# A change to a kernel

A Trainium2 kernel in raw Bass. Each change is traced through the code before it is run; then its result is given, and at the end why.

## The inputs

From the reference program:

~~~python
kernel_name = 'mk_xattn_seq_d4_seqx_r8_4fb54e'
~~~

The reference program's inputs, by name, type and shape:

~~~text
x: float32 [16, 128, 256]
ctx_2048: float32 [16, 128, 256]
mask_BxS2_ik0: int32 [16, 128]
mask_1x1xSxS2_fc1: float32 [1, 1, 128, 128]
mask_Bx1xSxS2_ff1: float32 [16, 1, 128, 128]
L0_xattn_Wq: float32 [16, 128]
L0_xattn_bq: float32 [16]
L0_xattn_Wk: float32 [16, 128]
L0_xattn_bk: float32 [16]
L0_xattn_Wv: float32 [128, 128]
L0_xattn_bv: float32 [128]
L1_xattn_q_w: float32 [256, 256]
L1_xattn_q_b: float32 [256]
L1_xattn_kv_w: float32 [256, 512]
L1_xattn_kv_b: float32 [512]
L1_xattn_out_w: float32 [256, 256]
L1_xattn_out_b: float32 [256]
L1_xattn_postnorm_w: float32 [256]
L1_xattn_mlp_w1: float32 [256, 1024]
L1_xattn_mlp_b1: float32 [1024]
L1_xattn_mlp_w2: float32 [1024, 256]
L1_xattn_mlp_b2: float32 [256]
L2_xattn_ln1_scale: float32 [256]
L2_xattn_ln1_offset: float32 [256]
L2_xattn_wq1: float32 [256, 2048]
L2_xattn_bq1: float32 [2048]
L2_xattn_wk1: float32 [256, 2048]
L2_xattn_bk1: float32 [2048]
L2_xattn_wv1: float32 [256, 2048]
L2_xattn_bv1: float32 [2048]
L2_xattn_wo1: float32 [2048, 256]
L2_xattn_bo1: float32 [256]
L2_xattn_bias_k1: float32 [1, 1, 16, 128]
L2_xattn_bias_v1: float32 [1, 1, 16, 128]
L2_xattn_ln2_scale: float32 [256]
L2_xattn_ln2_offset: float32 [256]
L2_xattn_wq2: float32 [256, 2048]
L2_xattn_bq2: float32 [2048]
L2_xattn_wk2: float32 [256, 2048]
L2_xattn_bk2: float32 [2048]
L2_xattn_wv2: float32 [256, 2048]
L2_xattn_bv2: float32 [2048]
L2_xattn_wo2: float32 [2048, 256]
L2_xattn_bo2: float32 [256]
L2_xattn_bias_k2: float32 [1, 1, 16, 128]
L2_xattn_bias_v2: float32 [1, 1, 16, 128]
L2_xattn_ln_mlp_scale: float32 [256]
L2_xattn_ln_mlp_offset: float32 [256]
L2_xattn_w_fc1: float32 [256, 1024]
L2_xattn_b_fc1: float32 [1024]
L2_xattn_w_fc2: float32 [1024, 256]
L2_xattn_b_fc2: float32 [256]
L3_xattn_ln1_s: float32 [256]
L3_xattn_ln1_b: float32 [256]
L3_xattn_w_qkv: float32 [256, 768]
L3_xattn_b_qkv: float32 [768]
L3_xattn_w_ao: float32 [256, 256]
L3_xattn_b_ao: float32 [256]
L3_xattn_ln2_s: float32 [256]
L3_xattn_ln2_b: float32 [256]
L3_xattn_w_q: float32 [256, 256]
L3_xattn_b_q: float32 [256]
L3_xattn_w_kv: float32 [256, 512]
L3_xattn_b_kv: float32 [512]
L3_xattn_w_co: float32 [256, 256]
L3_xattn_b_co: float32 [256]
L3_xattn_ln3_s: float32 [256]
L3_xattn_ln3_b: float32 [256]
L3_xattn_w1: float32 [256, 1024]
L3_xattn_b1: float32 [1024]
L3_xattn_w2: float32 [1024, 256]
L3_xattn_b2: float32 [256]
~~~

## The kernel

This version passes the check below. Parts that the changes do not touch are left out, as marked.

~~~python
from contextlib import ExitStack
import concourse.bass as bass
from concourse import mybir
F32 = mybir.dt.float32
F32R = mybir.dt.float32r
I32 = mybir.dt.int32
ALU = mybir.AluOpType
ACT = mybir.ActivationFunctionType
AX = mybir.AxisListType
P = 128
B, S, D = 16, 128, 256
DC = D // P
GB = 4
G = B // GB
T = GB * S
D0 = 16
NH, DH = 16, 16
HPT = P // DH
QH = 4
H2, K2 = 16, 128
HG = 4
# ... lines 22 to 35 left out
    def __init__(self, t, full=None, empty=None):
        self.t, self.full, self.empty = t, full, empty
# ... lines 38 to 40 left out
        self.slot, self.t, self.n, self.before = slot, slot.t, slot.uses, slot.freed
class Ring:
# ... lines 43 to 46 left out
    def spare(self):
        return not self.full()
# ... lines 49 to 52 left out
        slot = self.slots[self.n % len(self.slots)]
        self.n += 1
        use = Use(slot)
        slot.taken, slot.uses = True, slot.uses + 1
# ... lines 57 to 75 left out
class Plan:
    def __init__(self, nc, ctx):
        self.nc, self.ctx = nc, ctx
        self.order, self.place, self.counts, self.sems, self.use, self.info = [], {}, {}, {}, {}, {}
    def emit(self, stage, *key, **info):
        n = self.counts.get(stage, 0)
        self.counts[stage] = n + 1
        assert (stage, *key) not in self.place, (stage, key)
        self.place[(stage, *key)] = n + 1
        self.order.append((stage, key))
        self.info[(stage, *key)] = info
    def sem(self, name):
        if name not in self.sems:
            self.sems[name] = self.ctx.enter_context(self.nc.semaphore(name.replace(".", "_").replace(":", "_")))
        return self.sems[name]
    def done(self, name, *key):
        stage = name.split(".")[1].split(":")[0]
        return self.sem(name), self.place[(stage, *key)]
    def event(self, ev):
        if ev is None:
            return None, 0
        if ev[0] == "full":
            u = self.use[ev[1:]]
            return u.slot.full, u.fill
        if ev[0] == "empty":
            u = self.use[ev[1:]]
            return u.slot.empty, u.n + 1
        if ev[0] == "dma":
            return self.sem(ev[1]), ev[2]
        return self.done(*ev)
    def bank(self, ring, *key):
        u = self.use[key] = ring.take()
        if key[0] not in ("acc", "side"):
            u.slot.fills += 1
            u.fill = u.slot.fills
    def slot(self, ring, *key):
        self.use[key] = ring.take()
    def free(self, *key, by=None):
        slot = self.use[key].slot
        slot.taken, slot.freed = False, by
    def until(self, ring):
        for _ in range(1000):
            if not ring.full():
                return
            yield
        raise AssertionError("two chains of stages wait for each other's buffers")
class Queue:
    def __init__(self, eng):
        self.eng, self.made = eng, {}
    def wait_ge(self, sem, value):
        if value > 0 and self.made.get(sem.name, 0) < value:
            self.eng.wait_ge(sem, value)
            self.made[sem.name] = value
def f32(ap):
    return ap.bitcast(F32)
def matmul_split(e, out, st, mv, start, stop, check=True):
    passes = [(st[0], mv[0]), (st[0], mv[1]), (st[1], mv[0])]
    for i, (a, b) in enumerate(passes):
        ins = e.matmul(out, a, b, start=start and i == 0, stop=stop and i == 2, skip_group_check=not check)
    return ins
PHASES = ("l0", "l1", "l2a", "l2m", "l3")
class Kernel:
    def __init__(self, nc, ctx, a, out):
        self.nc, self.ctx, self.a, self.out = nc, ctx, a, out
        self.pl = Plan(nc, ctx)
        self.norms, self.mlps, self.outs, self.nas, self.wts = {}, {}, {}, {}, {}
        self.x_done, self.dma_n = [None] * G, {}
    def sb(self, name, shape, dt=F32, scope=None):
        return (scope or self.ctx).enter_context(self.nc.sbuf_tensor(name, shape, dt))
    def ring(self, name, n, shape, dt=F32, scope=None):
        return Ring([Slot(self.sb(f"{name}{i}", shape, dt, scope)) for i in range(n)])
    def banks(self, *ids):
        return Ring([self.bank_slots[i] for i in ids])
    def cols(self, name):
        at = 0
        for n, c in COLUMNS.items():
            if n == name:
                return self.columns[:, at:at + c]
            at += c
        raise KeyError(name)
# ... lines 156 to 158 left out
    def load_weight(self, name, src, engine, view=None):
        pl, w = self.pl, self.wts[name]
# ... lines 161 to 174 left out
    def norm(self, u, g, src, src_done, gain, shift, rms, eps, dst, after=None):
        pl = self.pl
# ... lines 177 to 215 left out
        pl = self.pl
# ... lines 217 to 254 left out
    def project_cols(self, p, w, off, src, src_done, bias, dst, dst_key):
        pl = self.pl
        for j in range(DC):
            yield from pl.until(self.misc)
            pl.bank(self.misc, "cols", p, j)
            pl.emit("cols", p, j, w=w, off=off, src=src, src_done=src_done, bias=bias, dst=dst, dst_key=dst_key)
            pl.free("cols", p, j)
            yield
        return ("empty", "cols", p, DC - 1)
    def project_rows(self, p, w, off, src, src_done, dst_key):
        pl = self.pl
        for h in range(2):
            yield from pl.until(self.misc)
            pl.bank(self.misc, "rows", p, h)
            pl.emit("rows", p, h, w=w, off=off, src=src, src_done=src_done, dst_key=dst_key)
# ... lines 270 to 275 stand in the diff
        pl.slot(self.qm, "qm", t, qd)
        pl.emit("mq_dve" if qd == 0 else "mq_pool", t, qd)
        if qd == NH // QH - 1:
            pl.free("qT", t, by=("pool.mq_pool", t, qd))
    def narrow_attention(self, t, nsrc, q_done, k_done, project_v, mask, after_scores=None):
        pl = self.pl
        na = self.nas[t]
        masked = mask is not None
# ... lines 284 to 287 left out
        na.update(nsrc=nsrc, q_done=q_done, k_done=k_done, mask=mask)
        items = [(qd, b) for qd in range(NH // QH) for b in range(GB)]
        N = len(items)
        na["items"] = items
        made = {0}
        at_exp, at_tr, at_values = (1, 2, 4) if masked else (0, 1, 2)
        for step in range(N + at_values + 1):
            if masked and 0 <= step - at_exp < N:
# ... lines 296 to 311 stand in the diff
                        after_scores(("full", "scores", t, step, nsrc - 1))
                if masked:
                    pl.emit("mask_mul", t, step)
                else:
                    pl.emit("exps", t, step)
                for s in range(nsrc):
                    pl.free("scores", t, step, s)
            yield
            if step == 1:
                na["v"] = yield from project_v
            if 0 <= step - at_values < N:
                n = step - at_values
# ... lines 324 to 330 stand in the diff
                n = step - at_tr
                pl.emit("row_sums", t, n)
                pl.free("smax", t, n, by=("dve.row_sums", t, n))
                pl.slot(self.probT, "probT", t, n)
                for s in range(nsrc):
                    yield from pl.until(self.tr)
                    pl.bank(self.tr, "prob_tr", t, n, s)
                    pl.emit("prob_tr", t, n, s)
# ... lines 339 to 350 left out
        pl = self.pl
# ... lines 352 to 370 left out
    def norm_tiles(self, name, scope):
        return dict(st=self.sb(name + "_st", [P, GB, 6], F32, scope), mv=self.sb(name + "_mv", [P, GB, 2], F32, scope),
                    rs=self.sb(name + "_rs", [P, 5, GB], F32, scope))
    def plan(self):
        nc, a, pl = self.nc, self.a, self.pl
        self.x_tok = self.sb("x_tok", [P, B, D])
# ... lines 377 to 382 stand in the diff
        tiles += [self.ctx.enter_context(nc.psum_tensor(f"ps_{i}", [P, 512], F32))[:] for i in range(2, 8)]
        self.bank_slots = [Slot(t, pl.sem(f"pe.bank_full:{i}"), pl.sem(f"any.bank_empty:{i}")) for i, t in enumerate(tiles)]
        pl.emit("const")
        for phase in (self.plan_l0_l1, self.plan_l2_attention, self.plan_l2_mlp, self.plan_l3):
            with ExitStack() as scope:
# ... lines 388 to 390 left out
    def plan_l0_l1(self, scope):
        pl, a = self.pl, self.a
        self.phase = "l01"
        sb = lambda n, s, dt=F32: self.sb(n, s, dt, scope)
        self.wqT, self.wkT, self.wvT = (sb(n, [P, m]) for n, m in (("wqT", D0), ("wkT", D0), ("wvT", P)))
        self.bq0, self.bk0, self.bv0 = sb("bq0", [D0, 1]), sb("bk0", [D0, 1]), sb("bv0", [P, 1])
        for n, k, m in (("l1_wq", DC, D), ("l1_wo", DC, D), ("l1_w1", DC, F), ("l1_w2", FC, D)):
            self.wts[n] = dict(t=sb(n, [P, 2, k, m], F32R))
        self.wkv = sb("l1_wkv", [P, 2, 2, DC, D], F32R)
        self.wts["l1_wk"], self.wts["l1_wv"] = dict(t=self.wkv[:, 0]), dict(t=self.wkv[:, 1])
        self.l1_ob, self.l1_b2 = sb("l1_ob", [P, D]), sb("l1_b2", [P, D])
        self.ones = sb("ones_row", [1, P], F32R)
        pl.emit("l0_loads")
        with ExitStack() as l0_scope:
            self.plan_l0(l0_scope)
        self.barrier("l1")
        self.plan_l1(scope)
        self.barrier("l2a")
    def plan_l0(self, scope):
        pl, a = self.pl, self.a
# ... lines 411 to 415 left out
        scores, tr, acc, misc = self.banks(0, 1), self.banks(2, 3), self.banks(4, 5), self.banks(6, 7)
# ... lines 417 to 467 left out
        for step in range(B + 3):
# ... lines 469 to 473 left out
            if step > 0:
                next(w, None)
        run(w)
    def common(self, scope, name, nsrc, prob, probT):
        self.work = self.ring(name + "_work", 3, [P, GB * D], F32, scope)
# ... lines 479 to 485 stand in the diff
        self.rsum = self.ring(name + "_rsum", 2, [P, GB, NH], F32, scope)
        self.wide = self.ring(name + "_wide", 2, [P, 2, DC, T], F32R, scope)
        self.scores, self.tr, self.acc, self.side = self.banks(0, 1), self.banks(2, 3), self.banks(4, 5), self.banks(6, 7)
        self.misc = self.tr
    def plan_l1(self, scope):
# ... lines 491 to 503 stand in the diff
            yield from pl.until(self.wide)
            pl.slot(self.wide, "xs", t)
            for c in range(DC):
                yield from pl.until(self.tr)
                pl.bank(self.tr, "l1_xT", g, c)
                pl.emit("l1_xT", g, c, x_done=self.x_done[g])
                pl.free("l1_xT", g, c)
                yield
            xs_done = ("empty", "l1_xT", g, DC - 1)
            yield from pl.until(mask_i)
            pl.slot(mask_i, "mask_i", g)
            yield from pl.until(keys)
            pl.slot(keys, "keys", g)
            pl.emit("l1_mask_load", g)
            yield from pl.until(kT)
# ... lines 519 to 532 stand in the diff
            vs = []
            for i, (src, done) in enumerate(((("ctx", g), None), (("xs", t), begun[g][0]))):
                yield from pl.until(vv[i])
                pl.slot(vv[i], "vv", t, i)
                done = yield from self.project_rows(("l1_v", g, i), "l1_wv", 0, src, done, ("vv", t, i))
                vs.append((("vv", t, i), done))
            pl.free("xs", t, by=("full", "rows", ("l1_v", g, 1), 1))
# ... lines 540 to 566 left out
    def plan_l2_attention(self, scope):
        pl, a = self.pl, self.a
        self.phase = "l2a"
        sb = lambda n, s, dt=F32: self.sb(n, s, dt, scope)
# ... lines 571 to 618 left out
        items = [(at, hg, g, h) for at in range(2) for hg in range(H2 // HG) for g in range(G) for h in range(HG)]
        self.items = items
        N = len(items)
# ... lines 622 to 651 left out
        def scores(n):
# ... lines 653 to 716 left out
        for step in range(N + 3):
# ... lines 718 to 736 left out
        pl, a = self.pl, self.a
# ... lines 738 to 749 left out
        self.tr, self.side, self.misc = self.banks(2, 3), self.banks(4, 5, 0, 1), self.banks(6, 7)
# ... lines 751 to 768 left out
    def plan_l3(self, scope):
        pl, a = self.pl, self.a
        self.phase = "l3"
        sb = lambda n, s, dt=F32: self.sb(n, s, dt, scope)
        cols = {n: self.cols("L3_xattn_" + n)
# ... lines 774 to 780 left out
        qT = self.ring("l3_qT", 1, [P, DC, GB, S], F32, scope)
        kT = self.ring("l3_kT", 2, [P, DC, GB, 1, S], F32, scope)
# ... lines 783 to 801 left out
        def begin(g):
# ... lines 803 to 809 left out
            qd = yield from self.project_cols(("l3_q1", g), "l3_w_qkv", 0, hs, hd, cols["b_qkv"][:, 0:2], None, ("qT", t))
# ... lines 811 to 813 left out
        def attention1(g):
            t, hs = ("l3a", g), ("hs", ("l3n", 1, g))
            hd, qd, kd = begun[t]
# ... lines 817 to 822 left out
            mask = {"mul": lambda b: self.mask1[:, 0, :], "add": lambda b: self.mask1[:, 1, :], "ready": ("dve.l3_mask1",)}
            yield from self.narrow_attention(t, 1, qd, kd, project_v(), mask)
        def middle(g):
# ... lines 826 to 840 left out
            qd = yield from self.project_cols(("l3_q2", g), "l3_w_q", 0, ("hs", u), hd, cols["b_q"], None, ("qT", t))
# ... lines 842 to 845 left out
        def attention2(g):
            t = ("l3b", g)
            qd, kd = begun[t]
# ... lines 849 to 854 left out
            mask = {"mul": lambda b: ms[:, 0, b, :], "add": lambda b: ms[:, 1, b, :], "ready": ("pool.l3_mask2", g)}
# ... lines 856 to 873 left out
    def halves(self, src):
        if src[0] == "ctx":
            return self.ctxT[:, :, :, src[1] * T:(src[1] + 1) * T]
        return self.pl.use[src].t[:]
# ... lines 878 to 889 left out
    def sync_program(self, e):
        pl, a, q = self.pl, self.a, Queue(e)
        sem, use = pl.sem, pl.use
        def const():
            e.dma_start(self.columns[:], a["columns"]).then_inc(sem("sp.columns"), 16)
        def l0_loads():
            for t, s in ((self.wqT, a["L0_WqT"]), (self.wkT, a["L0_WkT"]), (self.wvT, a["L0_WvT"]),
                         (self.bq0, a["L0_xattn_bq"].unsqueeze(1)), (self.bk0, a["L0_xattn_bk"].unsqueeze(1)),
                         (self.bv0, a["L0_xattn_bv"].unsqueeze(1))):
                e.dma_start(t[:], s).then_inc(sem("sp.l0_small"), 16)
            for t, n in ((self.l1_ob, "L1_xattn_out_b"), (self.l1_b2, "L1_xattn_mlp_b2")):
                e.dma_start(t[:], a[n].partition_broadcast(P)).then_inc(sem("sp.l1_bias"), 16)
        def load_group(g):
            gb = slice(g * GB, (g + 1) * GB)
            e.dma_start(self.x_tok[:, gb, :], a["x"][gb].rearrange("b s d -> s b d")).then_inc(sem(f"sp.x{g}"), 16)
            u = use["ctx_tok", g]
            q.wait_ge(*pl.event(u.before))
            e.dma_start(u.t[:], a["ctx_2048"][gb].rearrange("b s d -> s b d")).then_inc(sem(f"sp.ctx{g}"), 16)
        def w(stage, name, c0):
            f, u = pl.info[stage, name, c0], use["staging", name, c0]
            q.wait_ge(*pl.event(u.before))
            e.dma_start(u.t[:, 0:f["m"] * f["n"]].rearrange("p (c n) -> p c n", c=f["m"]),
                        f["src"][c0 * P:(c0 + f["m"]) * P, :].rearrange("(c p) n -> p c n", p=P)).then_inc(
                            sem(f["landed"][1]), 16)
        def w_kv_load():
            u = use["staging", "l1_wkv"]
            q.wait_ge(*pl.event(u.before))
            e.dma_start(u.t[:].rearrange("p (c n) -> p c n", c=DC),
                        a["L1_xattn_kv_w"].rearrange("(c p) n -> p c n", p=P)).then_inc(
                            sem(pl.info["w_kv_load",]["landed"][1]), 16)
        def l1_mask_load(g):
            u = use["mask_i", g]
            q.wait_ge(*pl.event(u.before))
            e.dma_start(u.t[:], a["mask_BxS2_ik0"][g * GB:(g + 1) * GB].unsqueeze(0)).then_inc(sem("sp.l1_mask"), 16)
        def l2_loads():
            for i in range(2):
                e.dma_start(self.l2_bo[i][:], a[f"L2_xattn_bo{i + 1}"].partition_broadcast(P)).then_inc(sem("sp.l2_bias"), 16)
        def l2_w_load(k, at, hg):
            u, n = use["l2_staging", k, at, hg], str(at + 1)
            q.wait_ge(*pl.event(u.before))
            if k == "wo":
                src = a["L2_xattn_wo" + n][hg * HG * K2:(hg + 1) * HG * K2, :].rearrange("(c p) n -> p c n", p=P)
                dst = u.t[:].rearrange("p (c n) -> p c n", c=HG)
            else:
                src = a[f"L2_xattn_{k}{n}"].rearrange("(c p) n -> p c n", p=P)[:, :, hg * HG * K2:(hg + 1) * HG * K2]
                dst = u.t[:].rearrange("p (c n) -> p c n", c=DC)
            e.dma_start(dst, src).then_inc(sem(pl.info["l2_w_load", k, at, hg]["landed"][1]), 16)
        def l2m_loads():
            e.dma_start(self.l2m_b2[:], a["L2_xattn_b_fc2"].partition_broadcast(P)).then_inc(sem("sp.l2m_bias"), 16)
        def l3_loads():
            for n, t in self.l3_rows.items():
                e.dma_start(t[:], a["L3_xattn_" + n].partition_broadcast(P)).then_inc(sem("sp.l3_bias"), 16)
            e.dma_start(self.mask1[:, 0, :], a["mask_1x1xSxS2_fc1"][0, 0]).then_inc(sem("sp.l3_mask1"), 16)
        def l3_mask2_load(g):
            u = use["mask2", g]
            q.wait_ge(*pl.event(u.before))
            e.dma_start(u.t[:, 0], a["mask_Bx1xSxS2_ff1"][g * GB:(g + 1) * GB, 0].rearrange("b s t -> s b t")).then_inc(
                sem(pl.info["l3_mask2_load", g]["landed"][1]), 16)
        def store(g):
            q.wait_ge(*pl.event(pl.info["store", g]["after"]))
            gb = slice(g * GB, (g + 1) * GB)
            e.dma_start(self.out[gb].rearrange("b s d -> s b d"), self.x_tok[:, gb, :]).then_inc(sem("sp.store"), 16)
        stages = dict(const=const, l0_loads=l0_loads, load_group=load_group, w_kv_load=w_kv_load,
# ... lines 953 to 959 left out
        q.wait_ge(sem("sp.store"), 16 * G)
        e.nop()
    def gpsimd_program(self, e):
        pl, q = self.pl, Queue(e)
        sem, use = pl.sem, pl.use
        def const():
            e.memset(self.ident[:], 0.0).then_inc(sem("pool.const:z"), 1)
            e.memset(self.head_mask[:], 1.0).then_inc(sem("pool.const:z"), 1)
            q.wait_ge(sem("pool.const:z"), 2)
            e.affine_select(out=self.ident[:], in_=self.ident[:], compare_op=ALU.not_equal, fill=1.0, base=0,
                            pattern=[[-1, P]], channel_multiplier=1).then_inc(sem("pool.const:i"), 1)
            e.affine_select(out=self.head_mask[:], in_=self.head_mask[:], compare_op=ALU.is_ge, fill=0.0, base=0,
                            pattern=[[-DH, HPT]], channel_multiplier=1).then_inc(sem("pool.const:m"), 1)
            q.wait_ge(sem("pool.const:m"), 1)
            e.affine_select(out=self.head_mask[:], in_=self.head_mask[:], compare_op=ALU.is_ge, fill=0.0, base=DH - 1,
                            pattern=[[DH, HPT]], channel_multiplier=-1).then_inc(sem("pool.const"), 1)
        def l0_scores(b):
            pr, mx = use["prob", b].t, use["mx", b].t
            q.wait_ge(*pl.done("dve.l0_scores:r", b))
            e.tensor_tensor(pr[:], pr[:], mx[:, 2, :].unsqueeze(2).to_broadcast([P, 2, D]), ALU.mult).then_inc(
                sem("pool.l0_scores"), 1)
        def w_pool(name, c0):
# ... lines 982 to 986 left out
            e.tensor_scalar(hi, st, 1.0, 1.0, ALU.mult, ALU.mult).then_inc(sem("pool.w_pool:hi"), 1)
# ... lines 988 to 1015 left out
            e.tensor_tensor(x, x, f["bias"][:].unsqueeze(1).to_broadcast([P, GB, D]), ALU.add).then_inc(sem("pool.x_bias"), 1)
        def mq_pool(t, qd):
            self.masked_queries(q, e, "pool.mq_pool", t, qd)
        def mask_mul(t, n):
            mask = self.nas[t]["mask"]
# ... lines 1021 to 1023 left out
            e.tensor_tensor(pr[:, :, 0, :], pr[:, :, 0, :], mask["add"](b).unsqueeze(1).to_broadcast([P, QH, S]),
                            ALU.add).then_inc(sem("pool.mask_mul"), 1)
# ... lines 1026 to 1051 left out
        stages = dict(const=const, l0_scores=l0_scores, w_pool=w_pool, w_kv=w_kv, l2_w=l2_w, x_bias=x_bias, mq_pool=mq_pool,
# ... lines 1053 to 1057 left out
    def masked_queries(self, q, e, name, t, qd):
        pl = self.pl
        qm, qT = pl.use["qm", t, qd], pl.use["qT", t].t
        q.wait_ge(*pl.event(self.nas[t]["q_done"]))
        q.wait_ge(pl.sem("pool.const"), 1)
        q.wait_ge(*pl.event(qm.before))
# ... lines 1064 to 1068 left out
    def scalar_program(self, e):
        pl, q = self.pl, Queue(e)
        sem, use = pl.sem, pl.use
        def const():
            q.wait_ge(sem("sp.columns"), 16)
        def l0_project(b):
# ... lines 1075 to 1078 left out
            e.activation(qk.t[:, 1, :], bk.t[0:D0, D:2 * D], ACT.Identity, bias=self.bk0[:, 0:1]).then_inc(bk.slot.empty, 1)
# ... lines 1080 to 1082 left out
            q.wait_ge(*pl.done("dve.l0_project:v", b))
            e.activation(self.ctxT[:, 0, :, h], bv.t[:, 2 * P:4 * P].rearrange("p (c n) -> p c n", c=2), ACT.Copy).then_inc(
                sem("act.l0_project"), 1)
        def l0_scores(b):
            bk, pr, mx = use["l0_scores", b], use["prob", b], use["mx", b].t
            q.wait_ge(*pl.done("dve.l0_scores:m", b))
# ... lines 1089 to 1093 left out
        def l1_xT(g, c):
            bk, xs = use["l1_xT", g, c], use["xs", ("l1", g)]
            q.wait_ge(*pl.event(("full", "l1_xT", g, c)))
            q.wait_ge(*pl.event(xs.before))
            e.activation(xs.t[:, 0, c, :], bk.t, ACT.Copy).then_inc(sem("act.l1_xT"), 1)
# ... lines 1099 to 1102 left out
        def norm_tr(u, c):
            nm, bk, tmp = self.norms[u], use["norm_tr", u, c], use["ntmp", u]
            q.wait_ge(*pl.event(("full", "norm_tr", u, c)))
            q.wait_ge(*pl.event(tmp.before))
            e.activation(tmp.t[:].rearrange("p (c t) -> p c t", c=DC)[:, c, :], bk.t, ACT.Identity,
                         scale=nm["gain"][:, c:c + 1], bias=nm["shift"][:, c:c + 1] if nm["shift"] is not None else 0.0
                         ).then_inc(bk.slot.empty, 1)
        def mlp_gelu(m, pair):
            hid = use["hid", m, pair].t
            q.wait_ge(*pl.event(("empty", "mlp_up", m, 2 * pair + 1)))
            q.wait_ge(*pl.event(("empty", "mlp_up", m, 2 * pair)))
            e.activation(hid[:], hid[:], self.mlps[m]["func"]).then_inc(sem("act.mlp_gelu"), 1)
        def cols(p, j):
            f, bk = pl.info["cols", p, j], use["cols", p, j]
            dst = use[f["dst_key"]]
            out = dst.t[:, j] if f["dst"] is None else dst.t[:, j, :, f["dst"], :]
            q.wait_ge(*pl.event(("full", "cols", p, j)))
# ... lines 1120 to 1125 stand in the diff
            scale = float(DH) ** -0.5 if masked else 1.0 / DH
            view = self.ps_pair[:].rearrange("p k (h t) -> p (k h) t", h=512 // (nsrc * S))
            q.wait_ge(*pl.done("dve.mexps:m" if masked else "dve.exps:m", t, n))
            q.wait_ge(*pl.event(pr.before))
            for i in range(QH):
                src = pr.t[:, i, 0, :] if masked else view[:, i, :]
                ins = e.activation(pr.t[:, i].rearrange("p s t -> p (s t)"), src, ACT.Exp, bias=mx[:, 1, i:i + 1],
                                   scale=scale, accum_out=mx[:, 2, i:i + 1])
                if not masked and i % 2:
                    ins.then_inc(use["scores", t, n, i // 2].slot.empty, 1)
            if masked:
                ins.then_inc(sem("act.mexps"), 1)
        def prob_tr(t, n, s):
# ... lines 1139 to 1141 left out
            q.wait_ge(*pl.event(("full", "prob_tr", t, n, s)))
            q.wait_ge(*pl.event(pt.before))
            e.activation(pt.t[:, s, :, :], bk.t.rearrange("p (h t) -> p h t", h=QH), ACT.Copy).then_inc(bk.slot.empty, 1)
        def ao_tr(t, c):
            bk, aoT = use["ao_tr", t, c], use["aoT", t]
            q.wait_ge(*pl.event(("full", "ao_tr", t, c)))
            q.wait_ge(*pl.event(aoT.before))
            e.activation(aoT.t[:, 0, c, :], bk.t, ACT.Identity, bias=self.outs[t]["bv"][:, c:c + 1]).then_inc(
                sem("act.ao_tr"), 1)
        def l2_q(n):
            at, hg, g, h = self.items[n]
            bk, qt, hd = use["l2_q", n], use["l2_qT", n], hg * HG + h
            q.wait_ge(*pl.event(("full", "l2_q", n)))
            q.wait_ge(*pl.event(qt.before))
            e.activation(qt.t[:], bk.t, ACT.Identity, bias=self.cols(f"L2_xattn_bq{at + 1}")[:, hd:hd + 1]).then_inc(
                bk.slot.empty, 1)
        def l2_k(n):
# ... lines 1159 to 1162 left out
            e.activation(kt.t[:, :, 0:S], bk.t.rearrange("p (b t) -> p b t", b=GB), ACT.Identity,
                         bias=self.cols(f"L2_xattn_bk{at + 1}")[:, hd:hd + 1]).then_inc(bk.slot.empty, 1)
        def l2_scores(n):
            pr, mx = use["l2_prob", n], use["l2_mx", n].t
            banks = [use["l2_scores", n, i] for i in range(2)]
# ... lines 1168 to 1170 left out
            for b in range(GB):
                ins = e.activation(pr.t[:, b, 0:S + 1], banks[b // 2].t[:, (b % 2) * (S + 2):(b % 2) * (S + 2) + S + 1],
                                   ACT.Exp, bias=mx[:, 1, b:b + 1], scale=float(K2) ** -0.5, accum_out=mx[:, 2, b:b + 1])
                if b % 2:
                    ins.then_inc(banks[b // 2].slot.empty, 1)
        def l2_values(n):
# ... lines 1177 to 1179 left out
            q.wait_ge(*pl.event(ao.before))
            e.activation(ao.t[:, 0, :], bk.t, ACT.Identity, bias=self.cols(f"L2_xattn_bv{at + 1}")[:, hd:hd + 1]).then_inc(
                sem("act.l2_values"), 1)
        def l2_pbT(at, g):
            bk, pt = use["l2_pbT", at, g], use["pbT", at, g]
            q.wait_ge(*pl.event(("full", "l2_pbT", at, g)))
# ... lines 1186 to 1192 stand in the diff
            if stage in stages:
                stages[stage](*key)
# ... lines 1195 to 1200 stand in the diff
        def l0_project(b):
            bv, v = use["l0_v", b], use["v", b]
            h = slice(b * S, (b + 1) * S)
            q.wait_ge(*pl.event(("full", "l0_v", b)))
            q.wait_ge(*pl.event(v.before))
            e.tensor_copy(v.t[:].rearrange("p c n -> p (c n)"), bv.t[:, 0:2 * P]).then_inc(sem("dve.l0_project:v"), 1)
            hi, lo = self.ctxT[:, 0, :, h], self.ctxT[:, 1, :, h]
            q.wait_ge(*pl.done("act.l0_project", b))
            e.tensor_tensor(lo, bv.t[:, 2 * P:4 * P].rearrange("p (c n) -> p c n", c=2), f32(hi), ALU.subtract).then_inc(
                bv.slot.empty, 1)
        def l0_scores(b):
            bk, mx = use["l0_scores", b], use["mx", b]
            q.wait_ge(*pl.event(("full", "l0_scores", b)))
            q.wait_ge(*pl.event(mx.before))
            e.tensor_reduce(mx.t[:, 0, :], bk.t.rearrange("p (c n) -> p c n", c=2), AX.X, ALU.max, negate=True).then_inc(
                sem("dve.l0_scores:m"), 1)
            q.wait_ge(*pl.event(("empty", "l0_scores", b)))
            e.reciprocal(mx.t[:, 2, :], mx.t[:, 1, :]).then_inc(sem("dve.l0_scores:r"), 1)
        def l0_values(b):
# ... lines 1220 to 1223 left out
        def l0_out(b):
            bk, x = use["l0_out", b], self.x_tok[:, b, :]
            q.wait_ge(*pl.event(("full", "l0_out", b)))
            e.scalar_tensor_tensor(out=x, in0=bk.t[:, 0:D], scalar=self.bv0[:, 0:1], in1=x, op0=ALU.add,
                                   op1=ALU.add).then_inc(bk.slot.empty, 1)
        def w_dve(name, c0):
# ... lines 1230 to 1234 left out
            e.tensor_copy(hi, st).then_inc(sem("dve.w_dve:hi"), 1)
            q.wait_ge(*pl.done("dve.w_dve:hi", name, c0))
            e.tensor_tensor(lo, st, f32(hi), ALU.subtract).then_inc(sem("dve.w_dve"), 1)
        def l1_xT(g, c):
            bk, xs = use["l1_xT", g, c], use["xs", ("l1", g)].t
            q.wait_ge(*pl.done("act.l1_xT", g, c))
            e.tensor_tensor(xs[:, 1, c, :], bk.t, f32(xs[:, 0, c, :]), ALU.subtract).then_inc(bk.slot.empty, 1)
        def l1_key_mask(g):
            mi, ky = use["mask_i", g].t, use["keys", g]
            q.wait_ge(sem("sp.l1_mask"), 16 * pl.place["l1_mask_load", g])
            q.wait_ge(*pl.event(ky.before))
            e.tensor_scalar(ky.t[:], mi[:], 0.0, NEG, ALU.is_equal, ALU.mult).then_inc(sem("dve.l1_key_mask"), 1)
        def l1_y(g, i):
# ... lines 1248 to 1251 left out
            e.tensor_tensor(y, y, bk.t.rearrange("p (b d) -> p b d", b=2), ALU.add).then_inc(bk.slot.empty, 1)
        def norm_stats(u, half):
            nm = self.norms[u]
            st = nm["st"]["st"]
            q.wait_ge(*pl.event(nm["src_done"]))
# ... lines 1257 to 1279 left out
        def norm_xn(u, half):
# ... lines 1281 to 1289 left out
            for b in (2 * half, 2 * half + 1):
                dst = xn.t[:].rearrange("p (b d) -> p b d", b=GB)[:, b, :]
# ... lines 1292 to 1296 left out
        def norm_split(u, c):
            nm = self.norms[u]
            tmp = use["ntmp", u].t[:].rearrange("p (c t) -> p c t", c=DC)[:, c, :]
            dst = use[nm["dst"]]
# ... lines 1301 to 1317 left out
        def mlp_up(m, k):
# ... lines 1319 to 1321 left out
            e.tensor_scalar(hid.t[:, (k % 2) * T:(k % 2 + 1) * T], bk.t, f["b1"][:, k:k + 1], None, ALU.add).then_inc(
                bk.slot.empty, 1)
# ... lines 1324 to 1330 left out
        def rows(p, h):
            f, bk = pl.info["rows", p, h], use["rows", p, h]
            dst = use[f["dst_key"]]
# ... lines 1334 to 1336 left out
        def mq_dve(t, qd):
            self.masked_queries(q, e, "dve.mq_dve", t, qd)
        def mask_mul(t, n):
            mask, bk, pr = self.nas[t]["mask"], use["scores", t, n, 0], use["prob", t, n]
# ... lines 1341 to 1346 left out
        def exps(t, n):
            na, pr, mx = self.nas[t], use["prob", t, n].t, use["smax", t, n]
            masked, nsrc = na["mask"] is not None, na["nsrc"]
            scale = float(DH) ** -0.5 if masked else 1.0 / DH
            stage = "dve.mexps" if masked else "dve.exps"
            q.wait_ge(*pl.event(mx.before))
            if masked:
                q.wait_ge(*pl.done("pool.mask_mul", t, n))
                src = pr[:, :, 0, :]
            else:
                for s in range(nsrc):
                    q.wait_ge(*pl.event(("full", "scores", t, n, s)))
                src = self.ps_pair[:].rearrange("p k (h t) -> p (k h) t", h=512 // (nsrc * S))
# ... lines 1360 to 1362 left out
        def row_sums(t, n):
            qd, b = self.nas[t]["items"][n]
# ... lines 1365 to 1368 left out
        def prob_tr(t, n, s):
# ... lines 1370 to 1375 left out
        def ao_norm(t):
            N = len(self.nas[t]["items"])
# ... lines 1378 to 1388 left out
        def ao_tr(t, c):
            bk, aoT = use["ao_tr", t, c], use["aoT", t].t
            q.wait_ge(*pl.done("act.ao_tr", t, c))
            e.scalar_tensor_tensor(out=aoT[:, 1, c, :], in0=bk.t, scalar=self.outs[t]["bv"][:, c:c + 1],
                                   in1=f32(aoT[:, 0, c, :]), op0=ALU.add, op1=ALU.subtract).then_inc(bk.slot.empty, 1)
# ... lines 1394 to 1398 left out
        def l2_scores(n):
# ... lines 1400 to 1408 left out
            e.tensor_scalar(mx.t[:, 1, :], mx.t[:, 0, :], -(float(K2) ** -0.5), None, ALU.mult).then_inc(
# ... lines 1410 to 1420 left out
        def l2_values(n):
# ... lines 1422 to 1424 left out
            e.scalar_tensor_tensor(out=ao[:, 1, :], in0=bk.t, scalar=self.cols(f"L2_xattn_bv{at + 1}")[:, hd:hd + 1],
                                   in1=f32(ao[:, 0, :]), op0=ALU.add, op1=ALU.subtract).then_inc(bk.slot.empty, 1)
        def l2_bw(at, hg):
            bk, n = use["l2_bw", at, hg], str(at + 1)
            if hg == 0:
                q.wait_ge(sem("sp.columns"), 16)
# ... lines 1431 to 1443 left out
            else:
                q.wait_ge(*pl.event(("empty", "l2_bw", at, hg - 1)))
                e.tensor_tensor(self.BW[:], self.BW[:], bk.t[0:H2, 0:D], ALU.add).then_inc(bk.slot.empty, 1)
        def l3_mask1():
            q.wait_ge(sem("sp.l3_mask1"), 16)
# ... lines 1449 to 1455 stand in the diff
                      ao_norm=ao_norm, ao_tr=ao_tr, l2_v=l2_v, l2_scores=l2_scores, l2_norm=l2_norm, l2_tr=l2_tr,
                      l2_values=l2_values, l2_bw=l2_bw, l3_mask1=l3_mask1, phase=lambda name: self.phase_start(q, e, name))
        for stage, key in pl.order:
            if stage in stages:
                stages[stage](*key)
    def tensor_program(self, e):
        pl, q = self.pl, Queue(e)
        sem, use = pl.sem, pl.use
        def fill(*key):
            u = use[key]
            q.wait_ge(u.slot.empty, u.n)
            return u
        def const():
            q.wait_ge(sem("pool.const:i"), 1)
        def l0_project(b):
            g = b // GB
            x1, x2 = self.x_tok[:, b, :], use["ctx_tok", g].t[:, b % GB, :]
            q.wait_ge(sem("sp.l0_small"), 96)
            q.wait_ge(sem(f"sp.x{g}"), 16)
            q.wait_ge(sem(f"sp.ctx{g}"), 16)
# ... lines 1476 to 1484 left out
        def l0_scores(b):
# ... lines 1486 to 1491 left out
        def l0_values(b):
            pr = use["prob", b].t
            q.wait_ge(*pl.done("pool.l0_scores", b))
# ... lines 1495 to 1499 left out
        def l0_out(b):
            v, pt = use["v", b].t, use["probT", b].t
            q.wait_ge(*pl.event(("empty", "l0_tr", b)))
            q.wait_ge(*pl.done("dve.l0_project:v", b))
# ... lines 1504 to 1507 left out
        def l1_xT(g, c):
            q.wait_ge(*pl.event(pl.info["l1_xT", g, c]["x_done"]))
# ... lines 1510 to 1513 left out
        def norm_tr(u, c):
# ... lines 1515 to 1520 left out
        def mlp_up(m, k):
# ... lines 1522 to 1530 left out
        def mlp_down(m, k):
# ... lines 1532 to 1535 left out
            banks = [fill("side", m, i) for i in range(2)]
# ... lines 1537 to 1540 left out
            ins.then_inc(sem("pe.mlp_down"), 1)
        def cols(p, j):
            f = pl.info["cols", p, j]
            w, src = self.wts[f["w"]], self.halves(f["src"])
            q.wait_ge(*pl.event(w["done"]))
            q.wait_ge(*pl.event(f["src_done"]))
            bk = fill("cols", p, j)
            for c in range(DC):
# ... lines 1549 to 1554 stand in the diff
            q.wait_ge(*pl.event(w["done"]))
            q.wait_ge(*pl.event(f["src_done"]))
            bk = fill("rows", p, h)
            for b in (2 * h, 2 * h + 1):
                for c in range(DC):
                    ins = matmul_split(e, bk.t[:, (b % 2) * D:(b % 2 + 1) * D],
                                       [src[:, s, c, b * S:(b + 1) * S] for s in (0, 1)],
                                       [w["t"][:, s, c, f["off"]:f["off"] + D] for s in (0, 1)], c == 0, c == DC - 1)
# ... lines 1563 to 1591 stand in the diff
            bk = fill("prob_tr", t, n, s)
            for i in range(QH):
                ins = e.transpose(bk.t[:, i * S:(i + 1) * S], pr[:, i, s, :], self.ident[:])
            ins.then_inc(bk.slot.full, 1)
        def values(t, n):
            na = self.nas[t]
            (qd, b), nsrc, pt = na["items"][n], na["nsrc"], use["probT", t, n].t
            for s in range(nsrc):
                q.wait_ge(*pl.event(("empty", "prob_tr", t, n, s)))
# ... lines 1601 to 1610 left out
        def ao_tr(t, c):
# ... lines 1612 to 1618 left out
        def out_proj(t, h):
            w, aoT = self.wts[self.outs[t]["w"]], use["aoT", t].t
            for c in range(DC):
                q.wait_ge(*pl.event(("empty", "ao_tr", t, c)))
# ... lines 1623 to 1642 left out
        def l2_q(n):
            at, hg, g, h = self.items[n]
            w, hT = weights_ready("wq", at, hg), use["hT", at, g].t
            q.wait_ge(*pl.event(pl.info["l2_q", n]["h_done"]))
# ... lines 1647 to 1704 left out
        def l2_out(n):
# ... lines 1706 to 1708 left out
            banks = [fill("side", ("l2", n - h), i) for i in range(2)]
# ... lines 1710 to 1714 left out
        def l2_out_bias(at, g):
            n = self.items.index((at, H2 // HG - 1, g, 0))
            pt = use["pbT", at, g].t
            q.wait_ge(*pl.event(("empty", "l2_pbT", at, g)))
            q.wait_ge(*pl.event(("empty", "l2_bw", at, H2 // HG - 1)))
            for b in range(GB):
                bk = use["side", ("l2", n), b // 2]
                ins = e.matmul(bk.t[:, (b % 2) * D:(b % 2 + 1) * D], pt[:, b, :], self.BW[:], start=False, stop=True,
# ... lines 1723 to 1729 stand in the diff
        for stage, key in pl.order:
            if stage in stages:
                stages[stage](*key)
    def build(self):
        self.plan()
# ... lines 1735 to 1764 left out
~~~

## The check

Each version is built for the chip and then run in the instruction-level simulator with its race detector on. The run must end, and the outputs must be finite and agree with the reference within bounds. A version can fail by a data race, a semaphore race, a deadlock, NaN or inf, wrong values, a read of memory that it has not written, or a refusal by the build. The simulator fills memory that was never written with NaN and refuses most reads of bytes that still belong to an earlier tile.

## Change 1, to the kernel above

~~~diff
--- before.py
+++ after.py
@@ -270,6 +270,15 @@
             pl.free("rows", p, h)
             yield
         return ("empty", "rows", p, 1)
+    def project_queries(self, p, w, src, src_done, t):
+        pl = self.pl
+        for j in range(DC):
+            yield from pl.until(self.misc)
+            pl.bank(self.misc, "cols", p, j)
+            pl.emit("queries", p, j, w=w, src=src, src_done=src_done, t=t)
+            pl.free("cols", p, j)
+            yield
+        return ("empty", "cols", p, DC - 1)
     def mask_queries(self, t, qd):
         pl = self.pl
         yield from pl.until(self.qm)
@@ -296,16 +305,18 @@
                 pl.emit("mexps", t, step - at_exp)
             if step < N:
                 qd, b = items[step]
-                if qd not in made:
+                if masked and qd not in made:
                     yield from self.mask_queries(t, qd)
                     made.add(qd)
                 for s in range(nsrc):
                     pl.bank(self.scores, "scores", t, step, s)
                 pl.slot(self.prob, "prob", t, step)
                 pl.slot(self.smax, "smax", t, step)
-                pl.emit("scores", t, step)
-                if b == GB - 1:
+                pl.emit("scores" if masked else "key_scores", t, step)
+                if masked and b == GB - 1:
                     pl.free("qm", t, qd, by=("full", "scores", t, step, nsrc - 1))
+                if not masked and step == N - 1:
+                    pl.free("qp", t, by=("full", "scores", t, step, nsrc - 1))
                 if step == N - 1:
                     pl.free("kT", t, by=("full", "scores", t, step, nsrc - 1))
                     if after_scores is not None:
@@ -324,7 +335,7 @@
                 pl.emit("values", t, n)
                 pl.free("probT", t, n, by=("pe.values", t, n))
                 yield
-            if step < N and qd + 1 < NH // QH and qd + 1 not in made and self.qm.spare():
+            if masked and step < N and qd + 1 < NH // QH and qd + 1 not in made and self.qm.spare():
                 yield from self.mask_queries(t, qd + 1)
                 made.add(qd + 1)
             if 0 <= step - at_tr < N:
@@ -377,6 +388,8 @@
         self.ctxT = self.sb("ctxT", [P, 2, DC, B * S], F32R)
         self.ident = self.sb("ident", [P, P])
         self.head_mask = self.sb("head_mask", [P, HPT])
+        self.parity = self.sb("parity", [P, 2])
+        self.l1_qb2 = self.sb("l1_qb2", [P, 2, DC])
         self.columns = self.sb("columns", [P, sum(COLUMNS.values())])
         self.ps_pair = self.ctx.enter_context(nc.psum_tensor("ps_scores", [P, 2, 512], F32))
         tiles = [self.ps_pair[:, i, :] for i in range(2)]
@@ -479,7 +492,8 @@
         self.xn = self.ntmp = self.hid = self.ao = self.work
         self.st = self.norm_tiles(name, scope)
         self.hids = self.ring(name + "_hids", 2, [P, 2, T], F32R, scope)
-        self.qm = self.ring(name + "_qm", 2, [P, QH, GB, S], F32, scope)
+        if nsrc == 1:
+            self.qm = self.ring(name + "_qm", 2, [P, QH, GB, S], F32, scope)
         self.prob = self.ring(name + "_prob", prob, [P, QH, nsrc, S], F32, scope)
         self.probT = self.ring(name + "_probT", probT, [P, nsrc, QH, S], F32, scope)
         self.smax = self.ring(name + "_smax", prob, [P, 4, QH], F32, scope)
@@ -491,13 +505,13 @@
         pl = self.pl
         self.phase = "l1"
         self.common(scope, "l1", 2, 2, 2)
-        qT = self.ring("l1_qT", 1, [P, DC, GB, S], F32, scope)
+        qp = self.ring("l1_qp", 2, [P, DC, 2, GB, S], F32, scope)
         kT = self.ring("l1_kT", 2, [P, DC, GB, 2, S], F32, scope)
         vv = [self.ring(f"l1_vv{i}", 1, [P, GB, D], F32, scope) for i in range(2)]
         mask_i = self.ring("l1_mask_i", 1, [1, GB, S], I32, scope)
         keys = self.ring("l1_keys", 1, [1, GB, S], F32R, scope)
-        qb, bk1, bv1, pw, b1 = (self.cols(n) for n in (
-            "L1_xattn_q_b", "L1_kv_b_k", "L1_kv_b_v", "L1_xattn_postnorm_w", "L1_xattn_mlp_b1"))
+        bk1, bv1, pw, b1 = (self.cols(n) for n in (
+            "L1_kv_b_k", "L1_kv_b_v", "L1_xattn_postnorm_w", "L1_xattn_mlp_b1"))
         begun = {}
         def begin(g):
             t = ("l1", g)
@@ -519,14 +533,13 @@
             pl.slot(kT, "kT", t)
             for i, (src, done) in enumerate(((("ctx", g), None), (("xs", t), xs_done))):
                 k_done = yield from self.project_cols(("l1_k", g, i), "l1_wk", 0, src, done, bk1, i, ("kT", t))
-            yield from pl.until(qT)
-            pl.slot(qT, "qT", t)
-            q_done = yield from self.project_cols(("l1_q", g), "l1_wq", 0, ("xs", t), xs_done, qb, None, ("qT", t))
+            yield from pl.until(qp)
+            pl.slot(qp, "qp", t)
+            q_done = yield from self.project_queries(("l1_q", g), "l1_wq", ("xs", t), xs_done, t)
             pl.emit("l1_key_mask", g)
             pl.free("mask_i", g, by=("dve.l1_key_mask", g))
             yield
             self.nas[t] = dict(g=g, q_done=q_done)
-            yield from self.mask_queries(t, 0)
             begun[g] = xs_done, q_done, k_done
         def values(g):
             t = ("l1", g)
@@ -1120,6 +1133,15 @@
             q.wait_ge(*pl.event(dst.before))
             e.activation(out, bk.t.rearrange("p (b t) -> p b t", b=GB), ACT.Identity, bias=f["bias"][:, j:j + 1]).then_inc(
                 bk.slot.empty, 1)
+        def queries(p, j):
+            bk, dst = use["cols", p, j], use["qp", pl.info["queries", p, j]["t"]]
+            q.wait_ge(sem("dve.const"), 1)
+            q.wait_ge(*pl.event(("full", "cols", p, j)))
+            q.wait_ge(*pl.event(dst.before))
+            for i in range(2):
+                ins = e.activation(dst.t[:, j, i], bk.t.rearrange("p (b t) -> p b t", b=GB), ACT.Identity,
+                                   scale=self.parity[:, i:i + 1], bias=self.l1_qb2[:, i, j:j + 1])
+            ins.then_inc(bk.slot.empty, 1)
         def exps(t, n):
             na, pr, mx = self.nas[t], use["prob", t, n], use["smax", t, n].t
             masked, nsrc = na["mask"] is not None, na["nsrc"]
@@ -1186,7 +1208,7 @@
             q.wait_ge(*pl.event(pt.before))
             e.activation(pt.t[:].rearrange("h b t -> h (b t)"), bk.t[0:H2, :], ACT.Copy).then_inc(bk.slot.empty, 1)
         stages = dict(const=const, l0_project=l0_project, l0_scores=l0_scores, l1_xT=l1_xT, norm_sqrt=norm_sqrt,
-                      norm_tr=norm_tr, mlp_gelu=mlp_gelu, cols=cols, exps=exps, mexps=exps, prob_tr=prob_tr, ao_tr=ao_tr, l2_q=l2_q,
+                      norm_tr=norm_tr, mlp_gelu=mlp_gelu, cols=cols, queries=queries, exps=exps, mexps=exps, prob_tr=prob_tr, ao_tr=ao_tr, l2_q=l2_q,
                       l2_k=l2_k, l2_scores=l2_scores, l2_values=l2_values, l2_pbT=l2_pbT,
                       phase=lambda name: self.phase_start(q, e, name))
         for stage, key in pl.order:
@@ -1195,6 +1217,15 @@
     def vector_program(self, e):
         pl, q = self.pl, Queue(e)
         sem, use = pl.sem, pl.use
+        def const():
+            q.wait_ge(sem("pool.const"), 1)
+            q.wait_ge(sem("sp.columns"), 16)
+            e.tensor_reduce(self.parity[:], self.head_mask[:].rearrange("p (h i) -> p i h", i=2), AX.X, ALU.add).then_inc(
+                sem("dve.const:p"), 1)
+            q.wait_ge(sem("dve.const:p"), 1)
+            for i in range(2):
+                ins = e.tensor_scalar(self.l1_qb2[:, i, :], self.cols("L1_xattn_q_b"), self.parity[:, i:i + 1], None, ALU.mult)
+            ins.then_inc(sem("dve.const"), 1)
         def l0_loads():
             q.wait_ge(sem("sp.l0_small"), 96)
             e.tensor_scalar(self.ones[:], self.wvT[0:1, :], 0.0, 1.0, ALU.mult, ALU.add).then_inc(sem("dve.l0_loads"), 1)
@@ -1449,7 +1480,7 @@
             e.tensor_scalar(self.mask1[:, 1, :], self.mask1[:, 0, :], -1.0, 40000.0, ALU.add, ALU.mult).then_inc(
                 sem("dve.l3_mask1"), 1)
         self.rms = self.recips = 0
-        stages = dict(l0_loads=l0_loads, l0_project=l0_project, l0_scores=l0_scores, l0_values=l0_values, l0_out=l0_out, w_dve=w_dve,
+        stages = dict(const=const, l0_loads=l0_loads, l0_project=l0_project, l0_scores=l0_scores, l0_values=l0_values, l0_out=l0_out, w_dve=w_dve,
                       l1_xT=l1_xT, l1_key_mask=l1_key_mask, l1_y=l1_y, norm_stats=norm_stats, norm_var=norm_var,
                       norm_xn=norm_xn, norm_split=norm_split, x_add=x_add, mlp_up=mlp_up, mlp_hid=mlp_hid, rows=rows,
                       mq_dve=mq_dve, mask_mul=mask_mul, exps=exps, mexps=exps, row_sums=row_sums, prob_tr=prob_tr,
@@ -1549,6 +1580,16 @@
                 ins = matmul_split(e, bk.t, [w["t"][:, s, c, f["off"] + j * P:f["off"] + (j + 1) * P] for s in (0, 1)],
                                    [src[:, s, c, :] for s in (0, 1)], c == 0, c == DC - 1)
             ins.then_inc(bk.slot.full, 1)
+        def queries(p, j):
+            f = pl.info["queries", p, j]
+            w, src = self.wts[f["w"]], self.halves(f["src"])
+            q.wait_ge(*pl.event(w["done"]))
+            q.wait_ge(*pl.event(f["src_done"]))
+            bk = fill("cols", p, j)
+            for c in range(DC):
+                ins = matmul_split(e, bk.t, [w["t"][:, s, c, j * P:(j + 1) * P] for s in (0, 1)],
+                                   [src[:, s, c, :] for s in (0, 1)], c == 0, c == DC - 1)
+            ins.then_inc(bk.slot.full, 1)
         def rows(p, h):
             f = pl.info["rows", p, h]
             w, src = self.wts[f["w"]], self.halves(f["src"])
@@ -1563,29 +1604,34 @@
             ins.then_inc(bk.slot.full, 1)
         def scores(t, n):
             na = self.nas[t]
-            (qd, b), nsrc = na["items"][n], na["nsrc"]
-            keys, j = nsrc * S, qd * QH // HPT
-            hpb = 512 // keys
+            (qd, b), j = na["items"][n], na["items"][n][0] * QH // HPT
             qm, k = use["qm", t, qd].t, use["kT", t].t
             q.wait_ge(*pl.event(na["k_done"]))
+            q.wait_ge(*pl.done("dve.mq_dve" if qd == 0 else "pool.mq_pool", t, qd))
+            bk = fill("scores", t, n, 0)
+            for i in range(QH):
+                ins = e.matmul(bk.t[:, i * S:(i + 1) * S], qm[:, i, b, :], k[:, j, b, 0, :], start=i == 0, stop=True,
+                               skip_group_check=True)
+            ins.then_inc(bk.slot.full, 1)
+        def key_scores(t, n):
+            na = self.nas[t]
+            (qd, b), j = na["items"][n], na["items"][n][0] * QH // HPT
+            qp, k, ky = use["qp", t].t, use["kT", t].t, use["keys", na["g"]].t
+            q.wait_ge(*pl.event(na["k_done"]))
             q.wait_ge(*pl.event(na["q_done"]))
-            q.wait_ge(*pl.done("dve.mq_dve" if qd == 0 else "pool.mq_pool", t, qd))
-            if na["mask"] is None:
-                q.wait_ge(*pl.done("dve.l1_key_mask", na["g"]))
-            for s in range(nsrc):
-                bk = fill("scores", t, n, s)
-                if na["mask"] is None or n:
-                    pass
-                for i in range(hpb):
-                    ins = e.matmul(bk.t[:, i * keys:(i + 1) * keys], qm[:, s * hpb + i, b, :],
-                                   k[:, j, b].rearrange("p s t -> p (s t)"), start=i == 0, stop=na["mask"] is not None,
-                                   skip_group_check=True)
-                if na["mask"] is None:
-                    ky = use["keys", na["g"]].t
-                    ins = e.matmul(bk.t.rearrange("p (h s t) -> p h s t", h=hpb, s=nsrc)[:, :, 0, :], self.ones[:],
-                                   ky[:, b, :].unsqueeze(1).to_broadcast([1, hpb, S]), start=False, stop=True,
-                                   skip_group_check=True)
-                ins.then_inc(bk.slot.full, 1)
+            q.wait_ge(*pl.done("dve.l1_key_mask", na["g"]))
+            banks = [fill("scores", t, n, s) for s in range(2)]
+            for s in range(2):
+                e.matmul(banks[s].t.rearrange("p (h s t) -> p h s t", h=2, s=2)[:, :, 0, :], self.ones[:],
+                         ky[:, b, :].unsqueeze(1).to_broadcast([1, 2, S]), start=True, stop=False, skip_group_check=True)
+            for i in range(2):
+                for s in range(2):
+                    r = 32 * (2 * (qd % 2) + s)
+                    ins = e.matmul(banks[s].t[:, i * 2 * S:(i + 1) * 2 * S], qp[r:r + 32, j, i, b, :],
+                                   k[r:r + 32, j, b].rearrange("p s t -> p (s t)"), start=False, stop=True,
+                                   tile_position=(r, 0), skip_group_check=True)
+                    if i == 1:
+                        ins.then_inc(banks[s].slot.full, 1)
         def prob_tr(t, n, s):
             pr = use["prob", t, n].t
             q.wait_ge(*pl.event(self.exps_done(t, n)))
@@ -1723,7 +1769,8 @@
                                skip_group_check=True)
             ins.then_inc(sem("pe.l2_out_bias"), 1)
         stages = dict(const=const, l0_project=l0_project, l0_scores=l0_scores, l0_values=l0_values, l0_out=l0_out,
-                      l1_xT=l1_xT, norm_tr=norm_tr, mlp_up=mlp_up, mlp_down=mlp_down, cols=cols, rows=rows, scores=scores,
+                      l1_xT=l1_xT, norm_tr=norm_tr, mlp_up=mlp_up, mlp_down=mlp_down, cols=cols, queries=queries, rows=rows, scores=scores,
+                      key_scores=key_scores,
                       prob_tr=prob_tr, values=values, ao_tr=ao_tr, out_proj=out_proj, l2_v=l2_v, l2_q=l2_q, l2_k=l2_k,
                       l2_scores=l2_scores, l2_tr=l2_tr, l2_values=l2_values, l2_bw=l2_bw, l2_pbT=l2_pbT, l2_out=l2_out,
                       l2_out_bias=l2_out_bias, phase=lambda name: self.phase_start(q, e, name))
~~~

### Trace

1. Hunks in order.
- `project_queries` takes misc banks under key `cols` and emits `queries`.
- `narrow_attention` keeps `qm` for masked chains; unmasked ones emit `key_scores` and free `qp`.
- Two small global tiles, `parity` and `l1_qb2`, are added.
- `qm` is allocated only for `nsrc == 1`.
- `l1_qT` (1 slot) becomes `l1_qp` (2 slots).
- `begin` calls the new projection and drops the mask call.
- ACT gains `queries`, DVE gains `const`, PE gains `queries` and `key_scores`, and `scores` is narrowed.
- The stage dictionaries are extended.

2. Space in L1. `qm` was 2 x 4x4x128x4 = 16 KiB and `qT` 2x4x128x4 = 4 KiB. `qp` is 2 x (2x2x4x128x4) = 16 KiB. The phase shrinks by 4 KiB. The other phases gain 24 bytes before any padding; their totals cannot be formed.

3. Who writes `parity`? DVE `const` waits for `pool.const` 1, the last increment of the Pool chain that builds `head_mask`. The view `"p (h i) -> p i h"` with i=2 turns 8 columns into [P,2,4], and the X reduction gives [P,2]. Partition p in local head h has one 1, at column h, so `parity[p,i]` is 1 exactly when h%2 == i. The next instructions read it after `q.wait_ge(sem("dve.const:p"), 1)`, which covers the same-engine read after write that the Trainium skill's vector page warns of. `columns` is covered by the wait for 16.

4. Is one increment enough for both `l1_qb2` halves? Only the i=1 instruction increments `dve.const`. The vector queue is strict FIFO, and the i=0 write goes before it on the same engine. ACT waits for 1 before its first read. The `const` stage is emitted first; Pool and sync do not wait on DVE there, so this wait makes no cycle.

5. ACT `queries`, j=0 then j=1. Output `dst.t[:, j, i]` is [P,4,128], input bank [P,512] seen as [P,4,128]. `scale` and `bias` are [P,1] fp32 operands, a form `norm_tr` also has. The result is parity*q + parity*b, so the other head's 16 rows become exactly zero. Both reads of the bank are issued before `ins.then_inc(bk.slot.empty, 1)`, which hangs on the second. One empty increment per fill matches `q_done = ("empty","cols",p,1)`.

6. PE `queries` is `cols` with offset 0: `l1_wq` columns j*128 to j*128+127, moving 512, two c steps of three passes. Start falls on the first pass of c=0 only. The full increment is single, as `pl.bank` counts. The key `("l1_q", g)` collides with no `l1_k` or `l1_v` key.

7. Is `qp` reused early? Slot g%2 is taken again at g+2. `dst.before` is the full event of bank 1 for item N-1 of group g. In `key_scores` the last matmul is i=1, s=1, which increments that bank. The skill says matmuls complete in program order, row tiles included, so all reads of `qp` and `kT` are behind it. With `until(qp)` in plan order, no wait points at a later stage.

8. Heads and rows. Item qd=0: j=0, s=0 gives r=0, s=1 gives r=32. For qd=1: r=64 and 96. For qd=2: j=1, r=0 and 32. For qd=3: j=1, r=64 and 96. The old code put head 4*qd+2*s+i into bank s, block i. That head's rows in its chunk start at 16*(4*(qd%2)+2s+i) = r+16i, and i is its parity. The zeroed half of `qp[r:r+32, j, i]` removes the neighbour head. The same dot product remains, placed at columns i*256 to i*256+255.

9. Accumulation bits. The mask matmul with `start=True` clears the bank and writes columns 0-127 and 256-383. The i=0 matmul covers 0-255: it adds on 0-127 where bits are set and overwrites 128-255 where they are clear. i=1 does likewise for 256-511. No second `start=True` follows, so no sum is lost. Adding NEG first instead of last changes rounding only where NEG is nonzero, and those exponentials vanish against the unmasked second source.

10. Bank reuse. `fill` waits `slot.empty` at u.n for both banks before any write. ACT `exps` increments each bank after i=1 and i=3, once per item. The DVE maximum precedes ACT's exponentials through `dve.exps:m`. Filling both at once adds a wait only on item n-1's `exps`, which does not need item n.

11. Who orders `ones` and `keys`? `ones` is written by DVE `l0_loads`, before `l1_key_mask` in that queue, and PE waits for `dve.l1_key_mask`. `k_done` and `q_done` are both waited before `qp` and `kT` are read. Earlier ACT writes of the same tiles precede those events. The free of `keys` is in lines left out; its likely event, passed through `after_scores`, still follows both mask matmuls.

12. Legality. Stationary [32,128] fp32, moving [32,256] fp32, output 256 columns in one bank. Operand starts 0/32/64/96 equal the row of `tile_position=(r, 0)`, and output partition 0 equals column 0. The skill allows these four rows. It states no fp32 restriction on row tiles.

13. Do different row tiles meet in one bank? The pairs s=0 and s=1 use separate banks, which is safe. But the mask matmul has K=1 at row 0 and no `tile_position`. With qd odd, the order is mask bank 0, mask bank 1 (rows at 0), then r=64 into bank 0, r=96 into bank 1. If the mask matmul occupies only row tile 0, the r=96 one may start while mask bank 1 still drains, and the PSUM page warns of this case. If it occupies the full rows, the later ones cannot overlap it. The printed lines do not say which mode it takes. With qd even, the r=0 matmul into bank 0 sits between the mask write of bank 1 and the r=32 write, which lessens the overlap. This remains the one open exposure.

14. Masked `scores`. With nsrc=1, hpb was 4 and keys 128, so the new columns i*S, `qm[:, i]` and `k[:, j, b, 0, :]` are the same accesses. The dropped `q_done` wait is implied by the mask stage it waits for. `stop=True` equals the old value. In `narrow_attention` `self.qm` is read only behind `masked`, and L1's `begin` no longer calls `mask_queries`, so L1 does not need it.

15. Weighing. Values, counts, slot reuse and deadlock all close. The riskiest new access is the r=96 write to bank 1 after the row-0 mask write. PE program order from the `for s in range(2)` mask loop, issued ahead of the head loop, closes it as far as completion order goes, but not for a row-tile bank conflict. The forecast is a pass, with a bank conflict as the main alternative.

Verdict before the run: it passes the check (chance of passing: 73 in 100).

### Result

The version failed with a data race.

~~~text
PsumBankConflict: PSUM bank conflict (core 0): PE WRITE(ps_scores) and the earlier PE WRITE(ps_scores) both use PSUM bank 1, partitions 0-31, and nothing orders them: the earlier instruction is PE instruction #270 and engine PE is only synchronized with PE instructions through #268. PSUM collision: two Tensor Engine matmuls from different row tiles (stationary operands at SBUF partitions 0 and 32, tiling mode 32x128) write the same PSUM bank quadrant (partitions 0-127 and 0-127) without ordering. The PE array runs different row tiles of one tiling mode concurrently; on trn2 this is NRT error 1004 (PSUM_COLLISION) at 4 or more fp32 columns per matmul and silently wrong sums at 1-2 columns.
Prior Instruction I-12710 :  PE Matmult out=[dt.float32@ps_scores_set+512:[[1024, 128], [256, 2], [1, 128]]] in=[dt.float32r@l1_keys0_set:[[512, 1], [0, 2], [1, 128]], dt.float32r@ones_row_set:[[128, 1], [1, 128]]] start_tensor_calc=True stop_tensor_calc=False tile_size=(32, 128) tile_position=(0, 0) 
Current Instruction I-12712 :  PE Matmult out=[dt.float32@ps_scores_set+512:[[1024, 128], [1, 256]]] in=[dt.float32@l1_kT0_set+65536:[[2048, 32], [1, 256]], dt.float32@l1_qp0_set+65536:[[2048, 32], [1, 128]]] start_tensor_calc=False stop_tensor_calc=True tile_size=(32, 128) tile_position=(32, 0) 
~~~

## Trying a fix

Step 13 found it: PE instruction #270 is the mask matmul into bank 1, row tile 0; I-12712 is its r=32 partner at qd=0, `tile_position` (32, 0). Head matmuls must wait until both masks complete, which also covers r=64 and r=96.

~~~diff
--- before.py
+++ after.py
@@ -1623,6 +1623,8 @@
             banks = [fill("scores", t, n, s) for s in range(2)]
             for s in range(2):
-                e.matmul(banks[s].t.rearrange("p (h s t) -> p h s t", h=2, s=2)[:, :, 0, :], self.ones[:],
-                         ky[:, b, :].unsqueeze(1).to_broadcast([1, 2, S]), start=True, stop=False, skip_group_check=True)
+                ins = e.matmul(banks[s].t.rearrange("p (h s t) -> p h s t", h=2, s=2)[:, :, 0, :], self.ones[:],
+                               ky[:, b, :].unsqueeze(1).to_broadcast([1, 2, S]), start=True, stop=False, skip_group_check=True)
+            ins.then_inc(sem("pe.key_scores:m"), 1)
+            q.wait_ge(*pl.done("pe.key_scores:m", t, n))
             for i in range(2):
                 for s in range(2):
~~~

The second mask matmul increments once per item, and `pl.done` gives that item's place in the emission order, so the counts match. Both masks use one row tile and complete in order. Each bank then sees a single head row tile until `fill` waits for its drain. The new risk is one more semaphore, and a fault hidden after the first item, such as the mixed add and overwrite of the i=0 matmul. Both look small. Chance of passing: 86 in 100.

The patched version passed the check.

The pass confirms that the wait closes every pair the check saw; the patched version was not run on a chip. It cures the fault. "Head matmuls must wait until both masks complete" is too wide: each needs only its own bank's mask, and the r=0 ones none, so some overlap between row tiles is given up. The row-tiled score matmuls stay. The printed lines show no other place to mend.

## Why change 1 failed

The deciding rule is in the message and in the Trainium skill's PSUM page: different row tiles of one tiling mode may run together and must not write one bank quadrant unordered. The page measured error 1004 at four or more columns; both matmuls here write 256, so where the two overlap on a chip the measured rule gives error 1004. In the passing kernel the head matmuls used all 128 rows of `qm`, so no second 32-row tile met the mask matmul.

The trace in hindsight. Step 13 reached the right kind of conflict and left it open. The mask operands `self.ones[:]` and `ky[:, b, :]` have one row at partition 0, and the message settles the mode: `tile_size=(32, 128)` at `tile_position=(0, 0)`.

Its remark that the r=0 matmul between the two "lessens the overlap" for even qd is no ground for a pass: no completion wait orders r=32 behind the mask, and that is the pair reported. For odd qd it named r=96 against the mask of bank 1, but r=64 meets the mask of bank 0 as well.

Step 15 said itself that PE program order does not close a row-tile bank conflict, and still forecast a pass. It called the r=96 write the riskiest access, while the first item's r=32 write is already the one reported. The account of the bits in step 9 holds only once the two writes are ordered, as they are in the patched version. The space and head-index sums of steps 2 and 8 recount correctly.

To carry over. When full-height matmuls are split into row tiles, list for each PSUM bank quadrant the row tile of every matmul of that tiling mode that writes it, one-row mask or bias matmuls included, and require one row tile per bank quadrant or a completion wait or an explicit drain between writes from different row tiles.
